# Layer-0 attention: PSUM bank assignment for the value product, and extra TensorE work in the step loop

A Trainium2 kernel in raw Bass, reviewed for correctness before it was run.

## The reference

~~~python
import numpy as np
import jax
import jax.numpy as jnp
def _softmax(x, axis=-1):
    return jax.nn.softmax(x, axis=axis)
def _gelu(x):
    return jax.nn.gelu(x, approximate=True)
def _silu(x):
    return jax.nn.silu(x)
def _sigmoid(x):
    return jax.nn.sigmoid(x)
def _layernorm(x, axis=-1, eps=1e-05):
    m = jnp.mean(x, axis=axis, keepdims=True)
    v = jnp.var(x, axis=axis, keepdims=True)
    return (x - m) / jnp.sqrt(v + eps)
def _scatter_add(tgt, idx, src, axis=0):
    return tgt.at[idx].add(src)
def _segment_sum(src, seg, n):
    return jax.ops.segment_sum(src, seg, n)
kernel_name = 'mk_flamingo_gated_d2_seqx_r4_fe3655'
def setup_inputs(seed: int=0):
    np.random.seed(seed)
    _w = jnp.asarray
    def _rec_inputs():
        import jax
        import jax.numpy as jnp
        _rk = jax.random.key(seed)
        x = -0.0002928 + 1 * jax.random.normal(jax.random.fold_in(_rk, 1), (64, 128, 256), jnp.float32)
        _lenS = 128 - jax.random.randint(jax.random.fold_in(_rk, 7), (64,), 0, max(1, 128 // 4) + 1, jnp.int32)
        _lenS2 = 128 - jax.random.randint(jax.random.fold_in(_rk, 8), (64,), 0, max(1, 128 // 4) + 1, jnp.int32)
        _ctx_1024P = jax.random.normal(jax.random.fold_in(_rk, 11), (64, 16, 256), jnp.float32)
        _ctx_1024c = jax.random.dirichlet(jax.random.fold_in(_rk, 511), 0.3 * jnp.ones((16,), jnp.float32), (64, 128))
        _ctx_1024t = jnp.einsum('bsk,bkd->bsd', _ctx_1024c, _ctx_1024P)
        _ctx_1024t = _ctx_1024t * jax.lax.rsqrt(jnp.mean(jnp.square(_ctx_1024t)) + 1e-12) * 0.953939
        ctx_1024 = -1.39393e-06 + 0.999914 * (_ctx_1024t + 0.3 * jax.random.normal(jax.random.fold_in(_rk, 611), (64, 128, 256), jnp.float32))
        _g = jax.random.normal(jax.random.fold_in(_rk, 9001), (2, 2), jnp.float32)
        _g = jnp.sign(_g) * jnp.maximum(jnp.abs(_g), 1.0) + (_g == 0) * 1.0
        g_xattn = _g[0]
        g_ffn = _g[1]
        return (x, ctx_1024, g_xattn, g_ffn)
    x, ctx_1024, g_xattn, g_ffn = _rec_inputs()
    def _L0_xattn_setup():
        import jax, jax.numpy as jnp
        import numpy as np
        NUM_HEADS = 16
        key = jax.random.key(seed)
        kq, kk, kv = jax.random.split(key, 3)
        b, s, h = (1, 1024, 256)
        q = jax.random.normal(kq, (b, s, h), dtype=jnp.float32)
        k = jax.random.normal(kk, (b, s, h), dtype=jnp.float32)
        v = jax.random.normal(kv, (b, s, h), dtype=jnp.float32)
        return {'q': q, 'k': k, 'v': v}
    _L0_xattn_all = _L0_xattn_setup()
    _L0_xattn_in = {k: v for k, v in _L0_xattn_all.items() if k in ()}
    del _L0_xattn_all
    def _L0_ffn_setup():
        import jax, jax.numpy as jnp
        import numpy as np
        B, S, D_MODEL, D_HIDDEN = (4, 512, 256, 1024)
        def act_quant(x):
            scale = 127.0 / jnp.clip(jnp.max(jnp.abs(x), axis=-1, keepdims=True), 1e-05)
            return jnp.clip(jnp.round(x * scale), -128, 127) / scale
        def weight_quant(w):
            scale = 1.0 / jnp.clip(jnp.mean(jnp.abs(w)), 1e-05)
            return jnp.clip(jnp.round(w * scale), -1, 1) / scale
        def bit_linear(x, w):
            xq = x + jax.lax.stop_gradient(act_quant(x) - x)
            wq = w + jax.lax.stop_gradient(weight_quant(w) - w)
            return jnp.einsum('bsd,hd->bsh', xq, wq)
        def depthwise_conv1d(x_bcl, w, b):
            y = jax.lax.conv_general_dilated(x_bcl, w, window_strides=(1,), padding=[(1, 1)], dimension_numbers=('NCH', 'OIH', 'NCH'), feature_group_count=x_bcl.shape[1])
            return y + b[None, :, None]
        key = jax.random.key(seed)
        ks = jax.random.split(key, 5)
        lim1 = 1.0 / np.sqrt(D_MODEL)
        lim2 = 1.0 / np.sqrt(D_HIDDEN)
        limc = 1.0 / np.sqrt(3.0)
        return {'x': jax.random.normal(ks[0], (B, S, D_MODEL), dtype=jnp.float32), 'w1': jax.random.uniform(ks[1], (D_HIDDEN, D_MODEL), jnp.float32, -lim1, lim1), 'conv_w': jax.random.uniform(ks[2], (D_HIDDEN, 1, 3), jnp.float32, -limc, limc), 'conv_b': jax.random.uniform(ks[3], (D_HIDDEN,), jnp.float32, -limc, limc), 'w2': jax.random.uniform(ks[4], (D_MODEL, D_HIDDEN), jnp.float32, -lim2, lim2)}
    _L0_ffn_all = _L0_ffn_setup()
    _L0_ffn_in = {k: v for k, v in _L0_ffn_all.items() if k in ('w1', 'conv_w', 'conv_b', 'w2')}
    del _L0_ffn_all
    def _L1_xattn_setup():
        import jax, jax.numpy as jnp
        import numpy as np
        BETA = 256
        NUM_HEADS = 16
        NORM = (BETA // NUM_HEADS) ** (-0.5)
        key = jax.random.key(seed)
        ks = jax.random.split(key, 6)
        B, N = (4, 512)
        D_in_q = D_in_k = D_in_v = 256
        D_out_k = D_out_v = 256
        q = jax.random.normal(ks[0], (B, N, D_in_q), dtype=jnp.float32)
        k = jax.random.normal(ks[1], (B, N, D_in_k), dtype=jnp.float32)
        v = jax.random.normal(ks[2], (B, N, D_in_v), dtype=jnp.float32)
        Wq = jax.random.normal(ks[3], (D_out_k, D_in_q), dtype=jnp.float32) * D_in_q ** (-0.5)
        Wk = jax.random.normal(ks[4], (D_out_k, D_in_k), dtype=jnp.float32) * D_in_k ** (-0.5)
        Wv = jax.random.normal(ks[5], (D_out_v, D_in_v), dtype=jnp.float32) * D_in_v ** (-0.5)
        return {'q': q, 'k': k, 'v': v, 'Wq': Wq, 'Wk': Wk, 'Wv': Wv}
    _L1_xattn_all = _L1_xattn_setup()
    _L1_xattn_in = {k: v for k, v in _L1_xattn_all.items() if k in ('Wq', 'Wk', 'Wv')}
    del _L1_xattn_all
    def _L1_ffn_setup():
        import jax, jax.numpy as jnp
        import numpy as np
        H = 256
        I = 128
        E = 8
        TOPK = 2
        NGROUP = 4
        TOPKG = 2
        SCALE = 1.0
        B, S = (4, 256)
        def _gate(xf, gate_weight, bias):
            T = xf.shape[0]
            logits = xf @ gate_weight.T
            scores = jax.nn.sigmoid(logits)
            scores_for_choice = scores + bias[None, :]
            gsz = E // NGROUP
            grp = scores_for_choice.reshape(T, NGROUP, gsz)
            group_scores = jax.lax.top_k(grp, 2)[0].sum(-1)
            _, group_idx = jax.lax.top_k(group_scores, TOPKG)
            rows = jnp.arange(T)[:, None]
            group_mask = jnp.zeros((T, NGROUP), xf.dtype).at[rows, group_idx].set(1.0)
            score_mask = jnp.broadcast_to(group_mask[:, :, None], (T, NGROUP, gsz)).reshape(T, E)
            tmp_scores = jnp.where(score_mask > 0, scores_for_choice, 0.0)
            _, topk_idx = jax.lax.top_k(tmp_scores, TOPK)
            topk_weight = jnp.take_along_axis(scores, topk_idx, axis=1)
            if TOPK > 1:
                topk_weight = topk_weight / (topk_weight.sum(-1, keepdims=True) + 1e-20)
            topk_weight = topk_weight * SCALE
            return (topk_idx, topk_weight)
        key = jax.random.key(seed)
        k0, k1, k2, k3, k4 = jax.random.split(key, 5)
        return {'hidden_states': jax.random.normal(k0, (B, S, H), jnp.float32), 'gate_weight': jax.random.normal(k1, (E, H), jnp.float32) * (1.0 / np.sqrt(H)), 'e_score_correction_bias': jnp.zeros((E,), jnp.float32), 'gate_proj': jax.random.normal(k2, (E, I, H), jnp.float32) * 0.02, 'up_proj': jax.random.normal(k3, (E, I, H), jnp.float32) * 0.02, 'down_proj': jax.random.normal(k4, (E, H, I), jnp.float32) * 0.02}
    _L1_ffn_all = _L1_ffn_setup()
    _L1_ffn_in = {k: v for k, v in _L1_ffn_all.items() if k in ('gate_weight', 'e_score_correction_bias', 'gate_proj', 'up_proj', 'down_proj')}
    del _L1_ffn_all
    return {'x': x, 'ctx_1024': ctx_1024, 'g_xattn': g_xattn, 'g_ffn': g_ffn, 'L0_ffn_w1': _L0_ffn_in['w1'], 'L0_ffn_conv_w': _L0_ffn_in['conv_w'], 'L0_ffn_conv_b': _L0_ffn_in['conv_b'], 'L0_ffn_w2': _L0_ffn_in['w2'], 'L1_xattn_Wq': _L1_xattn_in['Wq'], 'L1_xattn_Wk': _L1_xattn_in['Wk'], 'L1_xattn_Wv': _L1_xattn_in['Wv'], 'L1_ffn_gate_weight': _L1_ffn_in['gate_weight'], 'L1_ffn_e_score_correction_bias': _L1_ffn_in['e_score_correction_bias'], 'L1_ffn_gate_proj': _L1_ffn_in['gate_proj'], 'L1_ffn_up_proj': _L1_ffn_in['up_proj'], 'L1_ffn_down_proj': _L1_ffn_in['down_proj']}
def reference(x, ctx_1024, g_xattn, g_ffn, L0_ffn_w1, L0_ffn_conv_w, L0_ffn_conv_b, L0_ffn_w2, L1_xattn_Wq, L1_xattn_Wk, L1_xattn_Wv, L1_ffn_gate_weight, L1_ffn_e_score_correction_bias, L1_ffn_gate_proj, L1_ffn_up_proj, L1_ffn_down_proj):
    import jax
    import jax.numpy as jnp
    def _L0_xattn_ref(q, k, v):
        import jax, jax.numpy as jnp
        import numpy as np
        NUM_HEADS = 16
        b, s, hd = q.shape
        n = NUM_HEADS
        d = hd // n
        qh = q.reshape(b, s, n, d)
        kh = k.reshape(b, s, n, d)
        vh = v.reshape(b, s, n, d)
        scale = 1.0 / jnp.sqrt(jnp.float32(d))
        scores = jnp.einsum('bqnd,bknd->bnqk', qh, kh) * scale
        probs = jax.nn.softmax(scores, axis=-1)
        out = jnp.einsum('bnqk,bknd->bqnd', probs, vh)
        return out.reshape(b, s, hd)
    def _L0_ffn_ref(x, w1, conv_w, conv_b, w2):
        import jax, jax.numpy as jnp
        import numpy as np
        B, S, D_MODEL, D_HIDDEN = (4, 512, 256, 1024)
        def act_quant(x):
            scale = 127.0 / jnp.clip(jnp.max(jnp.abs(x), axis=-1, keepdims=True), 1e-05)
            return jnp.clip(jnp.round(x * scale), -128, 127) / scale
        def weight_quant(w):
            scale = 1.0 / jnp.clip(jnp.mean(jnp.abs(w)), 1e-05)
            return jnp.clip(jnp.round(w * scale), -1, 1) / scale
        def bit_linear(x, w):
            xq = x + jax.lax.stop_gradient(act_quant(x) - x)
            wq = w + jax.lax.stop_gradient(weight_quant(w) - w)
            return jnp.einsum('bsd,hd->bsh', xq, wq)
        def depthwise_conv1d(x_bcl, w, b):
            y = jax.lax.conv_general_dilated(x_bcl, w, window_strides=(1,), padding=[(1, 1)], dimension_numbers=('NCH', 'OIH', 'NCH'), feature_group_count=x_bcl.shape[1])
            return y + b[None, :, None]
        h = bit_linear(x, w1)
        h = depthwise_conv1d(h.transpose(0, 2, 1), conv_w, conv_b)
        h = h.transpose(0, 2, 1)
        h = jax.nn.silu(h)
        return bit_linear(h, w2)
    def _L1_xattn_ref(q, k, v, Wq, Wk, Wv):
        import jax, jax.numpy as jnp
        import numpy as np
        BETA = 256
        NUM_HEADS = 16
        NORM = (BETA // NUM_HEADS) ** (-0.5)
        qp = jax.nn.relu(jnp.einsum('bnd,od->bno', q, Wq))
        kp = jax.nn.relu(jnp.einsum('bnd,od->bno', k, Wk))
        vp = jax.nn.relu(jnp.einsum('bnd,od->bno', v, Wv))
        B, N, D = qp.shape
        dh = D // NUM_HEADS
        qh = qp.reshape(B, N, NUM_HEADS, dh)
        kh = kp.reshape(B, N, NUM_HEADS, dh)
        vh = vp.reshape(B, N, NUM_HEADS, vp.shape[-1] // NUM_HEADS)
        E = NORM * jnp.einsum('bqhd,bkhd->bhqk', qh, kh)
        A = jax.nn.softmax(E, axis=-1)
        out = jnp.einsum('bhqk,bkhd->bqhd', A, vh)
        return out.reshape(B, N, -1)
    def _L1_ffn_ref(hidden_states, gate_weight, e_score_correction_bias, gate_proj, up_proj, down_proj):
        import jax, jax.numpy as jnp
        import numpy as np
        H = 256
        I = 128
        E = 8
        TOPK = 2
        NGROUP = 4
        TOPKG = 2
        SCALE = 1.0
        B, S = (4, 256)
        def _gate(xf, gate_weight, bias):
            T = xf.shape[0]
            logits = xf @ gate_weight.T
            scores = jax.nn.sigmoid(logits)
            scores_for_choice = scores + bias[None, :]
            gsz = E // NGROUP
            grp = scores_for_choice.reshape(T, NGROUP, gsz)
            group_scores = jax.lax.top_k(grp, 2)[0].sum(-1)
            _, group_idx = jax.lax.top_k(group_scores, TOPKG)
            rows = jnp.arange(T)[:, None]
            group_mask = jnp.zeros((T, NGROUP), xf.dtype).at[rows, group_idx].set(1.0)
            score_mask = jnp.broadcast_to(group_mask[:, :, None], (T, NGROUP, gsz)).reshape(T, E)
            tmp_scores = jnp.where(score_mask > 0, scores_for_choice, 0.0)
            _, topk_idx = jax.lax.top_k(tmp_scores, TOPK)
            topk_weight = jnp.take_along_axis(scores, topk_idx, axis=1)
            if TOPK > 1:
                topk_weight = topk_weight / (topk_weight.sum(-1, keepdims=True) + 1e-20)
            topk_weight = topk_weight * SCALE
            return (topk_idx, topk_weight)
        Bv, Sv, Hv = hidden_states.shape
        xf = hidden_states.reshape(-1, Hv).astype(jnp.float32)
        topk_idx, topk_weight = _gate(xf, gate_weight.astype(jnp.float32), e_score_correction_bias.astype(jnp.float32))
        y = jnp.zeros_like(xf)
        for e in range(E):
            combine_w = jnp.where(topk_idx == e, topk_weight, 0.0).sum(-1)
            g = xf @ gate_proj[e].T
            u = xf @ up_proj[e].T
            o = jax.nn.silu(g) * u @ down_proj[e].T
            y = y + combine_w[:, None] * o
        return y.reshape(Bv, Sv, Hv)
    x = x + jnp.tanh(g_xattn[0]) * _L0_xattn_ref(_layernorm(x, axis=-1), ctx_1024, ctx_1024)
    x = x + jnp.tanh(g_ffn[0]) * _L0_ffn_ref(_layernorm(x, axis=-1), L0_ffn_w1, L0_ffn_conv_w, L0_ffn_conv_b, L0_ffn_w2)
    x = x + jnp.tanh(g_xattn[1]) * _L1_xattn_ref(_layernorm(x, axis=-1), ctx_1024, ctx_1024, L1_xattn_Wq, L1_xattn_Wk, L1_xattn_Wv)
    x = x + jnp.tanh(g_ffn[1]) * _L1_ffn_ref(_layernorm(x, axis=-1), L1_ffn_gate_weight, L1_ffn_e_score_correction_bias, L1_ffn_gate_proj, L1_ffn_up_proj, L1_ffn_down_proj)
    return x
_drawn_inputs = setup_inputs
def setup_inputs(seed=0):
    import zlib
    import numpy as np
    out = dict(_drawn_inputs(seed))
    spreads = {'g_ffn': (-1.0, 0.6), 'L1_ffn_e_score_correction_bias': (0.0, 0.8)}
    factors = {'L1_ffn_gate_weight': 8.0,
     'L1_ffn_gate_proj': 8.0,
     'L1_ffn_up_proj': 8.0,
     'L1_ffn_down_proj': 8.0}
    for name, (base, spread) in spreads.items():
        noise = np.random.default_rng([zlib.crc32(name.encode()), seed]).standard_normal(out[name].shape)
        drawn = base * np.exp(spread * noise) if base else spread * noise
        out[name] = jnp.asarray(drawn.astype(out[name].dtype))
    for name, factor in factors.items():
        out[name] = (out[name] * factor).astype(out[name].dtype)
    return out
~~~

## The kernel before

This version passed the check below.

Parts that the change does not touch are left out, as marked.

~~~python
from contextlib import ExitStack
import concourse.bass as bass
from concourse import mybir
F32 = mybir.dt.float32
F16 = mybir.dt.float16
ALU = mybir.AluOpType
ACT = mybir.ActivationFunctionType
AX = mybir.AxisListType
P = 128
TILES = 64
D = 256
DC = D // P
HEADS = 16
DH = D // HEADS
SLOT = 4 * DH
HG = 4
NG = HEADS // HG
PAIRS = HEADS // 2
UNROLL = 8
HID = 1024
HC = HID // P
GT = 4
GROUPS = TILES // GT
GW = GT * P
EXPERTS = 8
EGROUPS = 4
TOP = 2
WS = 32.0
XS = 64.0
LN_EPS = 1e-5
MAGIC = 12582912.0
# ... lines 32 to 49 left out
def load_stage(nc, io, m, sem):
# ... lines 51 to 59 left out
    with nc.Block() as block:
# ... lines 61 to 76 left out
        def _(pool):
# ... lines 78 to 81 left out
            pool.wait_ge(const_made, 2)
            nc.gpsimd.tensor_copy(m.ident16[:, :], m.ident32[:, :]).then_inc(const_made, 1)
            nc.gpsimd.memset(m.ones32[:, :], 1.0).then_inc(const_made, 1)
            pool.wait_ge(const_made, 4)
# ... lines 86 to 119 left out
def projection_weights(nc, io, m, w_hi, w_lo, psum, sem):
    with ExitStack() as ctx:
        raw = ctx.enter_context(nc.sbuf_tensor("proj_raw", [P, 3, DC, D], F32))
        scaled = ctx.enter_context(nc.sbuf_tensor("proj_scaled", [P, 3, DC, D], F32))
        hi = ctx.enter_context(nc.sbuf_tensor("proj_hi", [P, 3, DC, D], F16))
        lo = ctx.enter_context(nc.sbuf_tensor("proj_lo", [P, 3, DC, D], F16))
# ... lines 126 to 134 left out
        def _(dve):
# ... lines 136 to 139 left out
            for n in range(4):
                dve.wait_ge(turned, n + 1)
                dst = (w_hi, w_lo)[n // 2][:, n % 2, :]
                nc.vector.tensor_copy(dst, psum[n % 2][:, 0:6 * P]).then_inc(copied, 1)
            dve.wait_ge(copied, 4)
        @block.scalar
# ... lines 146 to 149 left out
        def _(pe):
            for n in range(4):
                pe.wait_ge(lo_ok, 1)
                reach(pe, copied, n - 1)
                src = (hi, lo)[n // 2]
                for k in range(6):
                    last = nc.tensor.transpose(psum[n % 2][:, k * P:(k + 1) * P],
                                               src[:, k // 2, k % 2, (n % 2) * P:(n % 2 + 1) * P], m.ident16[:, :])
                last.then_inc(turned, 1)
def attention_stage(nc, io, m, layer, sem_scope):
    L = layer
    scale = WS if layer else 1.0
    TL, SL, EL, VL = (n + L for n in (1, 2, 3, 4))
    last_lag = 1 + VL
    head = UNROLL * (-(-last_lag // UNROLL))
    with ExitStack() as ctx:
        def sem(name):
            return ctx.enter_context(nc.semaphore(f"a{layer}_{name}"))
        def sb(name, shape, dt):
            return ctx.enter_context(nc.sbuf_tensor(f"a{layer}_{name}", shape, dt))
        def bank(name, dt=F32):
            return ctx.enter_context(nc.psum_tensor(f"a{layer}_{name}", [P, 2048 // (4 if dt == F32 else 2)], dt))
        turn = [bank("turn0", F16), bank("turn1", F16)]
        if layer:
            w_hi, w_lo = sb("w_hi", [P, DC, 3 * D], F16), sb("w_lo", [P, DC, 3 * D], F16)
            projection_weights(nc, io, m, w_hi, w_lo, turn, sem)
        score = [bank(f"score{n}") for n in range(1 if layer else 2)]
        score_t = [bank("score_t0"), bank("score_t1")]
        out = [bank(f"out{n}") for n in range(1 if layer else 2)]
        if layer:
            q_ps, kv_ps = bank("q_ps"), bank("kv_ps")
        KR, NR = (2, 1) if layer else (UNROLL, 2)
        q_stack = sb("q_stack", [P, 2, HEADS, 4, DH], F16)
        k_stack = sb("k_stack", [P, KR, HEADS, 4, DH], F16)
        q_turned = sb("q_turned", [P, 4, HEADS // 2, P], F16)
        k_turned = sb("k_turned", [P, 4, HEADS // 2, P], F16)
        normed = sb("normed", [P, NR, D], F32)
        exp32 = sb("exp32", [P, NG, HG * P], F32)
        exp_hi = sb("exp_hi", [P, 2, NG, HG, P], F16)
        exp_lo = sb("exp_lo", [P, 2, NG, HG, P], F16)
        maxes = sb("maxes", [P, HEADS], F32)
        neg_max = sb("neg_max", [P, 2, 2, SLOT], F16)
        neg_max_t = sb("neg_max_t", [P, 2, P], F16)
        spread = sb("spread", [P, PAIRS, P], F16)
        rsum = sb("rsum", [P, HEADS], F32)
        mixed = sb("mixed", [P, HEADS, DH], F32)
        gate = sb("gate", [P, 1], F32)
        if layer:
            split = sb("split", [P, 2, 4, D], F16)
            split_t = sb("split_t", [P, 2, 4 * DC, P], F16)
            v_hi = sb("v_hi", [P, UNROLL, HEADS, DH + 1], F16)
            v_lo = sb("v_lo", [P, UNROLL, HEADS, DH], F16)
        made, nf_ok, qh_ok, ql_ok, kh_ok, kl_ok = (sem(n) for n in ("made", "nf_ok", "qh_ok", "ql_ok", "kh_ok", "kl_ok"))
        q_turn, k_turn, m_turn = sem("q_turn"), sem("k_turn"), sem("m_turn")
        q_copied, k_copied, m_copied = sem("q_copied"), sem("k_copied"), sem("m_copied")
        scores_ok, max_ok, neg_ok = sem("scores_ok"), sem("max_ok"), sem("neg_ok")
        scores_t_ok, exp_ok, exp_lo_ok = sem("scores_t_ok"), sem("exp_ok"), sem("exp_lo_ok")
        values_ok, out_read, fin_ok = sem("values_ok"), sem("out_read"), sem("fin_ok")
        if layer:
            nh_ok, nl_ok, ch_ok, cl_ok = sem("nh_ok"), sem("nl_ok"), sem("ch_ok"), sem("cl_ok")
            s_turn, s_copied, q_proj, kv_proj, vl_ok = sem("s_turn"), sem("s_copied"), sem("q_proj"), sem("kv_proj"), sem("vl_ok")
        with nc.Block() as block:
            @block.vector
            def _(dve):
# ... lines 214 to 219 left out
                if layer:
                    nc.vector.memset(v_hi[:, :, :, DH:DH + 1], 1.0).then_inc(made, 1)
                dve.wait_ge(made, 5 + L)
            @block.gpsimd
            def _(pool):
                nc.gpsimd.memset(spread[:], scale * scale).then_inc(kl_ok, 1)
                pool.wait_ge(kl_ok, 1)
                nc.gpsimd.affine_select(out=spread[:], in_=spread[:], pattern=[[-1, PAIRS], [0, P]],
                                        compare_op=ALU.is_equal, fill=0.0, base=0, channel_multiplier=1).then_inc(kl_ok, 1)
                pool.wait_ge(kl_ok, 2)
                nc.gpsimd.affine_select(out=spread[:], in_=spread[:], pattern=[[-1, PAIRS], [0, P]],
                                        compare_op=ALU.not_equal, fill=scale * scale, base=-SLOT, channel_multiplier=1).then_inc(kl_ok, 1)
                pool.wait_ge(kl_ok, 3)
        KL0 = 3
        with nc.Block() as block:
            heads = lambda ap: ap.rearrange("p (h d) -> p h d", h=HEADS)
            twice = lambda ap: ap.rearrange("p (h a d) -> p h a d", h=HEADS, a=1).broadcast_to([P, HEADS, 2, DH])
            @block.tensor
            def _(pe):
                def turn_maxima(t, u):
                    reach(pe, neg_ok, t + 1)
                    nc.tensor.transpose(score[-1][:, :].bitcast(F16)[:, 0:P], neg_max[:, u % 2, :, :].rearrange("p r n -> p (r n)"),
                                        m.ident16[:, :]).then_inc(m_turn, 1)
                def do_scores(t, u, g, after_turn):
                    if g == 0:
                        reach(pe, k_copied, t + 1)
                    reach(pe, max_ok, t * NG + (g + 1 - len(score)))
                    if g == len(score) - 1 and after_turn:
                        reach(pe, m_copied, t)
                    for k in range(HG):
                        h, half = head_of(g, k)
                        r = SLOT * half
                        last = nc.tensor.matmul(score[g % len(score)][:, k * P:(k + 1) * P], q_turned[r:r + SLOT, u % 4, h // 2, :],
                                                k_turned[r:r + SLOT, u % 4, h // 2, :], start=True, stop=True)
                    last.then_inc(scores_ok, 1)
                def do_scores_t(t, u, g):
                    if g == 0:
                        reach(pe, m_copied, t + 1)
                    reach(pe, exp_ok, t * NG + (g - 1))
                    for k in range(HG):
                        h, half = head_of(g, k)
                        r = SLOT * half
                        dst = score_t[g % 2][:, k * P:(k + 1) * P]
                        nc.tensor.matmul(dst, k_turned[r:r + SLOT, u % 4, h // 2, :], q_turned[r:r + SLOT, u % 4, h // 2, :],
                                         start=True, stop=False)
                        last = nc.tensor.matmul(dst, spread[r:r + SLOT, h // 2, :], neg_max_t[r:r + SLOT, u % 2, :], start=False, stop=True)
                    last.then_inc(scores_t_ok, 1)
                def do_values(t, u, g):
                    reach(pe, exp_lo_ok, t * NG + (g + 1))
                    if g == 0:
                        reach(pe, out_read, t + (1 - len(out)))
                    for k in range(HG):
                        h, _ = head_of(g, k)
                        c = h * (DH + 1)
                        dst = out[u % len(out)]
                        if layer:
                            vh, vl = v_hi[:, u, h, :], v_lo[:, u, h, :]
                        else:
                            one = k_stack[:, u, h, :, :].rearrange("p a d -> p (a d)")
                            vh, vl = one[:, 2 * DH:3 * DH + 1], one[:, DH:2 * DH]
                        nc.tensor.matmul(dst[:, c:c + DH + 1], exp_hi[:, u % 2, g, k, :], vh, start=True, stop=False)
                        nc.tensor.matmul(dst[:, c:c + DH], exp_hi[:, u % 2, g, k, :], vl, start=False, stop=False)
                        last = nc.tensor.matmul(dst[:, c:c + DH + 1], exp_lo[:, u % 2, g, k, :], vh, start=False, stop=True)
                    if g == NG - 1:
                        last.then_inc(values_ok, 1)
                def turn_stack(dst, stack, signal):
                    for n in range(PAIRS):
                        last = nc.tensor.transpose(dst[:, n * P:(n + 1) * P], stack[:, 2 * n:2 * n + 2, :, :].rearrange("p h a d -> p (h a d)"),
                                                   m.ident16[:, :])
                    last.then_inc(signal, 1)
                def turn_q(i, t, u):
                    reach(pe, ql_ok, t + 1)
                    if layer and inside(i - 1, TILES):
                        reach(pe, s_copied, i)
                    else:
                        reach(pe, q_copied, t)
                    turn_stack(turn[0], q_stack[:, u % 2, :, :, :], q_turn)
                def turn_k(t, u):
                    reach(pe, kl_ok, t + (1 + KL0))
                    reach(pe, k_copied, t)
                    turn_stack(turn[1], k_stack[:, u % KR, :, :, :], k_turn)
                if layer:
                    parts = ((0, w_hi), (0, w_lo), (2, w_hi))
                    def project(dst, first, cols, u, source, signal):
                        for n, (part, w) in enumerate(parts):
                            for c in range(DC):
                                last = nc.tensor.matmul(dst[:, 0:cols], split_t[:, u % 2, (part + source) * DC + c, :],
                                                        w[:, c, first:first + cols], start=(n == 0 and c == 0), stop=(n == 2 and c == DC - 1))
                        last.then_inc(signal, 1)
                def step(i, u):
                    run_turn, run_scores, run_exps, run_values = (inside(i - lag, TILES) for lag in (TL, SL, EL, VL))
                    run_project = layer and inside(i - 1, TILES)
                    uT, uS, uE, uV = ((u - lag) % UNROLL for lag in (TL, SL, EL, VL))
                    if run_exps:
                        turn_maxima(i - EL, uE)
                    if run_project:
                        reach(pe, s_copied, i)
                        reach(pe, ql_ok, i - 1)
                        project(q_ps, 0, D, (u - 1) % UNROLL, 0, q_proj)
                    for g in range(NG):
                        if run_scores:
                            do_scores(i - SL, uS, g, run_exps)
                        if g == 1 and run_turn:
                            turn_q(i, i - TL, uT)
                        if g == 2 and run_project:
                            reach(pe, vl_ok, i - 1)
                            project(kv_ps, D, 2 * D, (u - 1) % UNROLL, 1, kv_proj)
                        if run_values and g == 3:
                            for values_g in range(NG):
                                do_values(i - VL, uV, values_g)
                        if g == 3 and layer and inside(i, TILES):
                            reach(pe, nl_ok, i + 1)
                            reach(pe, cl_ok, i + 1)
                            if run_turn:
                                reach(pe, q_copied, i - (TL - 1))
                            else:
                                reach(pe, s_copied, i)
                            for n in range(4 * DC):
                                last = nc.tensor.transpose(turn[0][:, n * P:(n + 1) * P],
                                                           split[:, u % 2, n // DC, (n % DC) * P:(n % DC + 1) * P], m.ident16[:, :])
                            last.then_inc(s_turn, 1)
                        if run_exps:
                            do_scores_t(i - EL, uE, g)
                        if g == (1 if layer else 2) and run_turn:
                            turn_k(i - TL, uT)
                run_steps(pe, step, UNROLL, head, TILES, last_lag)
            @block.vector
            def _(dve):
                def take_max(t, g):
                    reach(dve, scores_ok, t * NG + (g + 1))
                    nc.vector.tensor_reduce(maxes[:, g * HG:(g + 1) * HG],
                                            score[g % len(score)][:, :].rearrange("p (h k) -> p h k", h=HG),
                                            AX.X, ALU.max).then_inc(max_ok, 1)
                def step(i, u):
                    run_stats = inside(i - 1 - VL, TILES)
                    run_front, run_project = inside(i, TILES), layer and inside(i - 1, TILES)
                    run_turn, run_scores, run_exps, run_values = (inside(i - lag, TILES) for lag in (TL, SL, EL, VL))
                    uT, uS, uE, uV = ((u - lag) % UNROLL for lag in (TL, SL, EL, VL))
                    if run_exps:
                        reach(dve, m_turn, i - (EL - 1))
                        nc.vector.tensor_copy(neg_max_t[:, uE % 2, :], score[-1][:, :].bitcast(F16)[:, 0:P]).then_inc(m_copied, 1)
                    if run_stats:
                        t = i - (1 + VL)
                        reach(dve, out_read, t + 1)
                        nc.vector.scalar_tensor_tensor(out=m.x[:, t, :], in0=mixed[:].rearrange("p h d -> p (h d)"), scalar=gate[:, 0:1],
                                                       in1=m.x[:, t, :], op0=ALU.mult, op1=ALU.add).then_inc(fin_ok, 1)
                    if run_front:
                        if layer:
                            reach(dve, nh_ok, i)
                            reach(dve, nl_ok, i)
                        else:
                            reach(dve, qh_ok, i - 1)
                            reach(dve, ql_ok, i - 1)
# ... lines 373 to 379 left out
                    if layer and inside(i - 2, TILES):
# ... lines 381 to 383 left out
                        nc.vector.scalar_tensor_tensor(out=v_lo[:, (u - 2) % UNROLL, :, :], in0=heads(kv_ps[:, D:2 * D]), scalar=0.0,
                                                       in1=v_hi[:, (u - 2) % UNROLL, :, 0:DH], op0=ALU.max, op1=ALU.subtract).then_inc(vl_ok, 1)
                    if run_project:
                        reach(dve, qh_ok, i)
# ... lines 388 to 395 left out
                        nc.vector.tensor_copy(q_turned[:, uT % 4, :, :], turn[0][:, :].rearrange("p (n k) -> p n k", k=P)).then_inc(q_copied, 1)
                    if run_front:
                        if layer:
                            reach(dve, nh_ok, i + 1)
                            nc.vector.tensor_tensor(split[:, u % 2, 2, :], normed[:, u % NR, :], split[:, u % 2, 0, :],
                                                    ALU.subtract).then_inc(nl_ok, 1)
                        else:
                            reach(dve, qh_ok, i + 1)
                            nc.vector.tensor_tensor(q_stack[:, u % 2, :, 2, :], heads(normed[:, u % NR, :]), q_stack[:, u % 2, :, 0, :],
                                                    ALU.subtract).then_inc(ql_ok, 1)
                    if run_scores:
                        take_max(i - SL, 2)
                    if run_turn:
                        reach(dve, k_turn, i - (TL - 1))
                        nc.vector.tensor_copy(k_turned[:, uT % 4, :, :], turn[1][:, :].rearrange("p (n k) -> p n k", k=P)).then_inc(k_copied, 1)
                    if run_scores:
                        take_max(i - SL, 3)
                        reach(dve, max_ok, (i - SL) * NG + NG)
                        nc.vector.tensor_scalar(neg_max[:, uS % 2, :, 0:PAIRS].rearrange("p r (a k) -> p r a k", k=HG),
                                                maxes[:, :].rearrange("p (a r k) -> p r a k", r=2, k=HG), -1.0 / (scale * scale), None,
                                                ALU.mult).then_inc(neg_ok, 1)
                    if layer and run_front:
                        reach(dve, s_turn, i + 1)
                        nc.vector.tensor_copy(split_t[:, u % 2, :, :], turn[0][:, :].rearrange("p (n k) -> p n k", k=P)).then_inc(s_copied, 1)
                    if run_values:
                        t = i - VL
                        reach(dve, values_ok, t + 1)
                        sums = out[uV % len(out)][:, 0:HEADS * (DH + 1)].rearrange("p (h d) -> p h d", h=HEADS)
                        nc.vector.reciprocal(rsum[:, :], sums[:, :, DH]).then_inc(fin_ok, 1)
                        reach(dve, fin_ok, t * 3 + 1)
                        nc.vector.tensor_tensor(mixed[:], sums[:, :, 0:DH], rsum[:, :, None].broadcast_to([P, HEADS, DH]),
                                                ALU.mult).then_inc(out_read, 1)
                run_steps(dve, step, UNROLL, head, TILES, last_lag)
            @block.scalar
            def _(act):
                nc.scalar.preload_act_table(ACT.Exp)
                def do_exp(t, u, g):
                    reach(act, scores_t_ok, t * NG + (g + 1))
                    if g == 0:
                        reach(act, values_ok, t - 1)
                    reach(act, exp_lo_ok, t * NG + (g - NG + 1))
                    nc.scalar.activation(exp32[:, g, :], score_t[g % 2][:, :], ACT.Exp, scale=DH ** -0.5 / (scale * scale))
                    nc.scalar.activation(exp_hi[:, u % 2, g, :, :].rearrange("p h q -> p (h q)"), score_t[g % 2][:, :],
                                         ACT.Exp, scale=DH ** -0.5 / (scale * scale)).then_inc(exp_ok, 1)
                def step(i, u):
                    run_exps = inside(i - EL, TILES)
                    uE = (u - EL) % UNROLL
                    if inside(i, TILES):
                        if layer:
                            reach(act, s_turn, i - 1)
                            nc.scalar.activation(split[:, u % 2, 1, :], m.ctx[:, i, :], ACT.Copy).then_inc(ch_ok, 1)
                        else:
                            reach(act, values_ok, i - 7)
                            nc.scalar.activation(k_stack[:, u, :, 0:3:2, :], twice(m.ctx[:, i, :]), ACT.Copy).then_inc(kh_ok, 1)
                    if layer and inside(i - 1, TILES):
# ... lines 451 to 455 left out
                    if inside(i, TILES):
                        reach(act, nf_ok, i + 1)
                        if layer:
                            nc.scalar.activation(split[:, u % 2, 0, :], normed[:, u % NR, :], ACT.Copy).then_inc(nh_ok, 1)
                        else:
                            reach(act, q_turn, i - 1)
                            nc.scalar.activation(q_stack[:, u % 2, :, 0:2, :], twice(normed[:, u % NR, :]), ACT.Copy).then_inc(qh_ok, 1)
# ... lines 463 to 465 left out
                    if layer and inside(i - 1, TILES):
                        reach(act, kv_proj, i)
                        nc.scalar.activation(k_stack[:, (u - 1) % 2, :, 0:3:2, :], twice(kv_ps[:, 0:D]), ACT.Relu)
                        reach(act, values_ok, i - 7)
                        nc.scalar.activation(v_hi[:, (u - 1) % UNROLL, :, 0:DH], heads(kv_ps[:, D:2 * D]), ACT.Relu).then_inc(kh_ok, 1)
                    if run_exps:
                        do_exp(i - EL, uE, 3)
                run_steps(act, step, UNROLL, head, TILES, last_lag)
            @block.gpsimd
            def _(pool):
                def step(i, u):
                    uE = (u - EL) % UNROLL
                    if inside(i, TILES):
                        if layer:
                            reach(pool, ch_ok, i + 1)
                            nc.gpsimd.tensor_tensor(split[:, u % 2, 3, :], m.ctx[:, i, :], split[:, u % 2, 1, :],
                                                    ALU.subtract).then_inc(cl_ok, 1)
                        else:
                            reach(pool, kh_ok, i + 1)
                            nc.gpsimd.tensor_tensor(k_stack[:, u, :, 1, :], heads(m.ctx[:, i, :]), k_stack[:, u, :, 0, :],
# ... lines 486 to 493 left out
def bitnet_stage(nc, io, m):
    lag, head = 3, 4
    with ExitStack() as ctx:
        def sem(name):
            return ctx.enter_context(nc.semaphore(f"b_{name}"))
        def sb(name, shape, dt=F32):
            return ctx.enter_context(nc.sbuf_tensor(f"b_{name}", shape, dt))
        def bank(name, dt=F32):
            return ctx.enter_context(nc.psum_tensor(f"b_{name}", [P, 2048 // (4 if dt == F32 else 2)], dt))
        turn = [bank("turn0", F16), bank("turn1", F16)]
        hid = [bank("hid0"), bank("hid1")]
        out = [bank("out0"), bank("out1")]
        peaks, spread_ps = bank("peaks"), bank("spread_ps")
        w1t = sb("w1t", [P, DC, HID], F16)
        w2t = sb("w2t", [P, HC, D], F16)
# ... lines 509 to 513 left out
        with ExitStack() as prep:
            raw = [prep.enter_context(nc.sbuf_tensor(f"b_raw{n}", [P, 2048], F32)) for n in range(2)]
            scaled = [prep.enter_context(nc.sbuf_tensor(f"b_scaled{n}", [P, 2048], F32)) for n in range(2)]
            tern = [prep.enter_context(nc.sbuf_tensor(f"b_tern{n}", [P, 2048], F16)) for n in range(2)]
            rows = prep.enter_context(nc.sbuf_tensor("b_rows", [P, 2], F32))
            inverse = prep.enter_context(nc.sbuf_tensor("b_inverse", [P, 2], F32))
# ... lines 520 to 531 left out
            def _(pe):
                pe.wait_ge(rows_ok, 2)
                nc.tensor.matmul(peaks[:, 0:2], m.ones32[:, :], rows[:, :], start=True, stop=True).then_inc(total_ok, 1)
                pe.wait_ge(chain, 13)
                for n in range(4):
                    reach(pe, copied, n - 1)
                    for k in range(8):
                        q = (n % 2) * 8 + k
                        a, b = (q % HC, q // HC) if n < 2 else (q % DC, q // DC)
                        width = D if n < 2 else HID
                        last = nc.tensor.transpose(turn[n % 2][:, k * P:(k + 1) * P],
                                                   tern[n // 2][:, a * width + b * P:a * width + (b + 1) * P], m.ident16[:, :])
                    last.then_inc(turned, 1)
            @block.vector
            def _(dve):
# ... lines 547 to 551 left out
                dve.wait_ge(w1_in, 16)
                nc.vector.tensor_reduce(rows[:, 0:1], raw[0][:], AX.X, ALU.add, apply_absolute_value=True).then_inc(rows_ok, 1)
                dve.wait_ge(w_in, 16)
                nc.vector.tensor_reduce(rows[:, 1:2], raw[1][:], AX.X, ALU.add, apply_absolute_value=True).then_inc(rows_ok, 1)
                dve.wait_ge(total_ok, 1)
                then(nc.vector.tensor_scalar(weight_mean[:], peaks[:, 0:2], 1.0 / (HID * D), 1e-5, ALU.mult, ALU.max))
# ... lines 558 to 568 left out
                for n in range(4):
                    dve.wait_ge(turned, n + 1)
                    dst = w1t[:, n % 2, :] if n < 2 else w2t[:, 4 * (n % 2):4 * (n % 2) + 4, :].rearrange("p c d -> p (c d)")
                    nc.vector.tensor_copy(dst, turn[n % 2][:, :]).then_inc(copied, 1)
                dve.wait_ge(copied, 4)
        normed = sb("normed", [P, GT, D])
# ... lines 575 to 584 left out
        POOL_CHUNKS = 4
        ROUND_ORDER = (4, 5, 0, 6, 1, 7, 2, 3)
        SPREAD_AT = 3
# ... lines 588 to 592 left out
        with nc.Block() as block:
            @block.tensor
            def _(pe):
# ... lines 596 to 605 left out
                def second_product(t, half):
# ... lines 607 to 609 left out
                    for n in range(half * HC // 2, (half + 1) * HC // 2):
                        c = ROUND_ORDER[n]
                        for k in range(GT):
                            last = nc.tensor.matmul(out[k // 2][:, (k % 2) * D:(k % 2 + 1) * D], ints[:, c, k * P:(k + 1) * P], w2t[:, c, :],
                                                    start=(n == 0 and k % 2 == 0), stop=(n == HC - 1), skip_group_check=True)
                    if half == 1:
                        last.then_inc(out_ok, 1)
                def step(j, u):
                    for c in range(HC):
# ... lines 619 to 625 left out
                        if c == SPREAD_AT and inside(j - 2, GROUPS):
                            reach(pe, diag_ok, j - 1)
                            nc.tensor.matmul(spread_ps[:, :], m.ones32[:, :], diagonal[:].rearrange("p t k -> p (t k)"),
                                             start=True, stop=True).then_inc(spread_ok, 1)
                    if inside(j - 2, GROUPS):
                        second_product(j - 2, 0)
                    if inside(j, GROUPS):
                        reach(pe, hi_ok, j + 1)
                        reach(pe, lo_ok, j + 1)
                        for d in range(DC):
                            reach(pe, t_copied, 2 * j + (d - 1))
                            for part in range(2):
                                for k in range(GT):
                                    n = part * GT + k
                                    last = nc.tensor.transpose(turn[d][:, n * P:(n + 1) * P], x_parts[:, part, k, d * P:(d + 1) * P], m.ident16[:, :])
                            last.then_inc(t_turn, 1)
                    if inside(j - 2, GROUPS):
# ... lines 643 to 645 left out
            def _(dve):
                def convolve(t, u, c):
                    reach(dve, tap_l, t * HC + (c + 1))
                    dst = hidden[:, u % 2, c, :].rearrange("p (t k) -> p t k", k=P)[:, :, 0:P - 1]
                    nc.vector.scalar_tensor_tensor(out=dst, in0=hid[c % 2][:, :].rearrange("p (t k) -> p t k", k=P)[:, :, 1:P],
                                                   scalar=taps[:, c, 2:3], in1=dst, op0=ALU.mult, op1=ALU.add).then_inc(tap_r, 1)
                def largest(t, u, half):
                    last = half == 1
                    reach(dve, hidden_ok, t * HC + (HC if last else HC // 2))
                    dst = peak_half if last else peak_t
                    src = hidden[:, u % 2, half * HC // 2:(half + 1) * HC // 2, :].rearrange("p c k -> p k c")
                    nc.vector.tensor_reduce(dst[:, :], src, AX.X, ALU.max, apply_absolute_value=True).then_inc(peak_ok, 1)
                    if last:
                        reach(dve, peak_ok, t * 3 + 2)
# ... lines 660 to 664 left out
                def round_hidden(t, u, n):
                    c = ROUND_ORDER[n]
                    if c < POOL_CHUNKS:
                        reach(dve, pool_mult, t * POOL_CHUNKS + (c + 1))
                    else:
                        reach(dve, mult_ok, t * (HC - POOL_CHUNKS) + (c - POOL_CHUNKS + 1))
                    if n == 0:
# ... lines 672 to 687 left out
                def quantise(j, part):
# ... lines 689 to 694 left out
                    if part == 1:
                        reach(dve, norm_ok, j + 1)
                        nc.vector.tensor_reduce(peak_in[:], normed[:], AX.X, ALU.max, apply_absolute_value=True).then_inc(in_ok, 1)
                    if part == 2:
                        reach(dve, in_ok, j * 4 + 1)
# ... lines 700 to 779 left out
            def _(pool):
                def step(j, u):
                    for c in range(HC):
                        if inside(j - 1, GROUPS):
                            n = (j - 1) * HC + c
                            reach(pool, tap_l, n + 1)
                            reach(pool, tap_r, n + 1)
                            dst = hidden[:, (u - 1) % 2, c, :].rearrange("p (t k) -> p t k", k=P)[:, :, 1:P]
                            nc.gpsimd.tensor_tensor(dst, dst, shifted[:, c % 2, :].rearrange("p (t k) -> p t k", k=P)[:, :, 0:P - 1],
                                                    ALU.add).then_inc(conv_ok, 1)
# ... lines 790 to 798 left out
def expert_stage(nc, io, m):
    lag, head = 2, 2
    with ExitStack() as ctx:
        def sem(name):
            return ctx.enter_context(nc.semaphore(f"e_{name}"))
        def sb(name, shape, dt=F32):
            return ctx.enter_context(nc.sbuf_tensor(f"e_{name}", shape, dt))
        def bank(name, dt=F32):
            return ctx.enter_context(nc.psum_tensor(f"e_{name}", [P, 2048 // (4 if dt == F32 else 2)], dt))
# ... lines 808 to 818 left out
        with ExitStack() as prep:
            raw = [prep.enter_context(nc.sbuf_tensor(f"e_raw{n}", [P, EXPERTS, D], F32)) for n in range(3)]
            hi = prep.enter_context(nc.sbuf_tensor("e_hi", [P, EXPERTS, D], F16))
            lo = prep.enter_context(nc.sbuf_tensor("e_lo", [P, EXPERTS, D], F16))
            raw_r = prep.enter_context(nc.sbuf_tensor("e_raw_r", [P, DC, EXPERTS], F32))
# ... lines 824 to 862 left out
            def _(dve):
                for n in range(3):
                    dve.wait_ge(loaded[n], 16 if n < 2 else 32)
                    nc.vector.tensor_scalar(raw[n][:], raw[n][:], WS, None, ALU.mult).then_inc(scaled_ok, 1)
                dve.wait_ge(loaded[3], 48)
# ... lines 868 to 871 left out
                for n in range(3):
# ... lines 873 to 875 left out
                    for k in range(4):
# ... lines 877 to 882 left out
                        src = turn[k % 2][:, :] if n < 2 else turn[k % 2][:, :].rearrange("p (e k) -> p e k", k=P)
                        nc.vector.tensor_copy(dst, src).then_inc(copied, 1)
                dve.wait_ge(copied, 12)
                dve.wait_ge(route_ok, 3)
# ... lines 887 to 917 left out
        CH = 18
        with nc.Block() as block:
            @block.sync
            def _(sp):
                view = io["out"].rearrange("b s d -> s b d")
                def step(j, u):
                    if inside(j - 2, GROUPS):
                        t = j - 2
                        reach(sp, fin_ok, t + 1)
                        sp.dma_start(view[:, (t * GT):(t * GT) + GT, :] if isinstance(t, int) else view[:, bass.ds(t * GT, GT), :],
                                     m.x[:, (t * GT):(t * GT) + GT, :] if isinstance(t, int) else m.x[:, bass.ds(t * GT, GT), :]).then_inc(stored, 16)
                run_steps(sp, step, 2, head, GROUPS, lag)
                sp.wait_ge(stored, 16 * GROUPS)
            @block.tensor
            def _(pe):
                terms = ((0, 0), (0, 1), (1, 0))
                def product(dst, w, u, e):
                    for n, (part, wpart) in enumerate(terms):
                        for d in range(DC):
# ... lines 937 to 977 left out
                def step(j, u):
                    for e in range(EXPERTS):
                        if inside(j - 1, GROUPS):
# ... lines 981 to 989 left out
                            reach(pe, act3_ok, n)
                            nc.tensor.matmul(weight_ps[:, :], select[:, e, :], w_turned[:, (u - 1) % 2, :], start=True, stop=True).then_inc(weight_ok, 1)
                        if inside(j, GROUPS):
                            if e == 1:
# ... lines 994 to 1121 left out
def build_program(nc, io):
    with ExitStack() as ctx:
        m = Shared()
        def sb(name, shape, dt=F32):
            return ctx.enter_context(nc.sbuf_tensor(name, shape, dt))
        def sem(name):
            return ctx.enter_context(nc.semaphore(name))
# ... lines 1129 to 1137 left out
        with ExitStack() as held:
            m.ctx = held.enter_context(nc.sbuf_tensor("ctx", [P, TILES, D], F32))
# ... lines 1140 to 1151 left out
_INS = ["x", "ctx_1024", "g_xattn", "g_ffn", "L0_ffn_w1", "L0_ffn_conv_w", "L0_ffn_conv_b", "L0_ffn_w2",
        "L1_xattn_Wq", "L1_xattn_Wk", "L1_xattn_Wv", "L1_ffn_gate_weight", "L1_ffn_e_score_correction_bias",
        "L1_ffn_gate_proj", "L1_ffn_up_proj", "L1_ffn_down_proj"]
def kernel(**inputs):
# ... lines 1156 to 1161 left out
    for name in _INS:
        a = np.ascontiguousarray(inputs[name])
        arrays[f"in_{name}"] = a
        io[name] = nc.dram_tensor(f"in_{name}", a.shape, mb.dt.from_np(a.dtype), kind="ExternalInput").ap()
    io["out"] = nc.dram_tensor("out", (TILES, P, D), mb.dt.float32, kind="ExternalOutput").ap()
# ... lines 1167 to 1170 left out
~~~

## The change

TensorE's clock drops when the array sits idle, and in the layer-0 attention pipeline it waits often on the other engines. The change has both layers use one `out` bank for the value product. In layer 0 the bank this frees becomes a scratch target, `unread`. In each layer-0 step, `keep_busy` then issues four full-width matmuls from constants into that bank, so the array stays active while results are computed as before.

~~~diff
--- before.py
+++ after.py
@@ -174,11 +174,13 @@
             w_hi, w_lo = sb("w_hi", [P, DC, 3 * D], F16), sb("w_lo", [P, DC, 3 * D], F16)
             projection_weights(nc, io, m, w_hi, w_lo, turn, sem)
         score = [bank(f"score{n}") for n in range(1 if layer else 2)]
         score_t = [bank("score_t0"), bank("score_t1")]
-        out = [bank(f"out{n}") for n in range(1 if layer else 2)]
+        out = bank("out")
         if layer:
             q_ps, kv_ps = bank("q_ps"), bank("kv_ps")
+        else:
+            unread = bank("unread")
         KR, NR = (2, 1) if layer else (UNROLL, 2)
         q_stack = sb("q_stack", [P, 2, HEADS, 4, DH], F16)
         k_stack = sb("k_stack", [P, KR, HEADS, 4, DH], F16)
         q_turned = sb("q_turned", [P, 4, HEADS // 2, P], F16)
@@ -266,13 +268,13 @@
                     last.then_inc(scores_t_ok, 1)
                 def do_values(t, u, g):
                     reach(pe, exp_lo_ok, t * NG + (g + 1))
                     if g == 0:
-                        reach(pe, out_read, t + (1 - len(out)))
+                        reach(pe, out_read, t)
                     for k in range(HG):
                         h, _ = head_of(g, k)
                         c = h * (DH + 1)
-                        dst = out[u % len(out)]
+                        dst = out
                         if layer:
                             vh, vl = v_hi[:, u, h, :], v_lo[:, u, h, :]
                         else:
                             one = k_stack[:, u, h, :, :].rearrange("p a d -> p (a d)")
@@ -305,8 +307,11 @@
                             for c in range(DC):
                                 last = nc.tensor.matmul(dst[:, 0:cols], split_t[:, u % 2, (part + source) * DC + c, :],
                                                         w[:, c, first:first + cols], start=(n == 0 and c == 0), stop=(n == 2 and c == DC - 1))
                         last.then_inc(signal, 1)
+                def keep_busy():
+                    for n in range(2):
+                        nc.tensor.matmul(unread[:, :], m.ident16[:, :], spread[:, 0:HG, :].rearrange("p n k -> p (n k)"), start=True, stop=True)
                 def step(i, u):
                     run_turn, run_scores, run_exps, run_values = (inside(i - lag, TILES) for lag in (TL, SL, EL, VL))
                     run_project = layer and inside(i - 1, TILES)
                     uT, uS, uE, uV = ((u - lag) % UNROLL for lag in (TL, SL, EL, VL))
@@ -316,8 +321,10 @@
                         reach(pe, s_copied, i)
                         reach(pe, ql_ok, i - 1)
                         project(q_ps, 0, D, (u - 1) % UNROLL, 0, q_proj)
                     for g in range(NG):
+                        if not layer and g % 2 == 0:
+                            keep_busy()
                         if run_scores:
                             do_scores(i - SL, uS, g, run_exps)
                         if g == 1 and run_turn:
                             turn_q(i, i - TL, uT)
@@ -419,9 +426,9 @@
                         nc.vector.tensor_copy(split_t[:, u % 2, :, :], turn[0][:, :].rearrange("p (n k) -> p n k", k=P)).then_inc(s_copied, 1)
                     if run_values:
                         t = i - VL
                         reach(dve, values_ok, t + 1)
-                        sums = out[uV % len(out)][:, 0:HEADS * (DH + 1)].rearrange("p (h d) -> p h d", h=HEADS)
+                        sums = out[:, 0:HEADS * (DH + 1)].rearrange("p (h d) -> p h d", h=HEADS)
                         nc.vector.reciprocal(rsum[:, :], sums[:, :, DH]).then_inc(fin_ok, 1)
                         reach(dve, fin_ok, t * 3 + 1)
                         nc.vector.tensor_tensor(mixed[:], sums[:, :, 0:DH], rsum[:, :, None].broadcast_to([P, HEADS, DH]),
                                                 ALU.mult).then_inc(out_read, 1)
~~~

## The check

The check is the build for the chip, then a run in the instruction-level simulator with its race detector on. The run must end, and the outputs must be finite and agree with the reference within bounds. The ways it can end:

A. it passes
B. a data race: two accesses to the same memory (SBUF, PSUM or DRAM) that nothing orders, a PSUM bank conflict among them
C. a semaphore race: a wait that different increments can meet, or an increment or clear that is not ordered with a wait and can change what the wait sees
D. deadlock or hang: instructions wait on each other for ever, whether the build finds the cycle, the simulator stops, or the run times out
E. NaN or inf turns up in an output or on the way
F. wrong values: finite, but they differ from the reference by more than the check allows
G. a read of memory that was never written or still holds another tile's data, or an access out of bounds
H. the build refuses the kernel: no space, an operand or instruction that the hardware rules do not allow, or a check of the builder such as low-precision accumulation
I. the chip stops the program with an error

## The review, before the run

**Single `out` bank, layer 0 (most consequential).** PE writes it in `do_values`; DVE reads it in the reciprocal and in the `mixed` multiply. The old wait, `t + (1 - len(out))`, was t-1 for two banks. The new `reach(pe, out_read, t)` is the value layer 1 already used with one bank.
- `out_read` rises once per tile, on the `mixed` multiply. That multiply follows `reach(dve, fin_ok, t * 3 + 1)`, so the reciprocal has finished reading too. Count t therefore means tiles 0..t-1 are fully read, and tile 0 needs nothing.
- Both users now index the same bank: `dst = out` and `sums = out[:, 0:HEADS * (DH + 1)]`, which is 272 of 512 columns. No visible `out[...]` list index remains.

**Deadlock from the tighter wait.** Layer 0 has TL, SL, EL, VL = 1, 2, 3, 4.
- At step i, PE needs `out_read >= i-4`, which DVE produces at the end of step i-1. DVE needs only `values_ok >= i-4` there, issued by PE in step i-1.
- PE's `turn_maxima(i - EL)` already waits for `neg_ok` from DVE step i-1, and only the value block follows that increment in DVE's step.
- While scores run, `do_scores` at g=3 also waits for `take_max(.., 1)` of DVE step i, which lies after step i-1's multiply. The new wait therefore bites only in the tail, where it still points backwards.
- ACT's waits on `values_ok` (t-1 and i-7) stay satisfied by earlier PE steps.

**Bank count.** Layer 0 holds turn 2, score 2, score_t 2, out 1 and unread 1, which is 8. Layer 1 holds 2+1+2+1+2 = 8. Neither exceeds the previous total.

**`keep_busy` operands.**
- `m.ident16` is [128,128] F16. `spread[:, 0:HG, :]` flattens to [128,512] F16. `unread` is [128,512] F32, exactly one bank.
- `spread` is fully written by the memset and two `affine_select` calls. `pool.wait_ge(kl_ok, 3)` closes that block before the main block starts, and `do_scores_t` already relies on this.
- `ident16` is closed by `pool.wait_ge(const_made, 4)` in the load stage. Step 0 may therefore run `keep_busy` with no wait of its own. All values are finite.

**`unread` itself.** Only PE touches it. Each matmul has `start=True, stop=True`, so no accumulation group stays open. The Trainium skill's PSUM page limits the clearing of written-bits to the bank being written, so no other bank's sums are affected. Repeated writes are PE after PE. The Trainium skill's TensorE page has matmuls completing in program order, and `last.then_inc` after groups of four already depends on that.

**Least trusted place: the end of the stage.** `last_lag` is 5, so step 68 on PE holds only four `keep_busy` matmuls, and nothing increments a semaphore after them. They could still be reading `spread` and writing `unread` when the block closes.
- PSUM: in the same allocation order `unread` becomes bitnet's `spread_ps`. PE writes that first, and `spread_ok` comes from that later PE matmul.
- SBUF: `spread` sits about 64.6 KB above the stage base. Bitnet's prep buffers (w1t, w2t, raw, scaled, tern) reach roughly 49 KB plus small tiles. By the time the main block reuses higher addresses, PE has raised `total_ok` and DVE has waited on it.
- The block exit should order the engines as well. DVE's last `m.x` update likewise has no visible wait before it.

**Rest.** `keep_busy` is guarded by `not layer`, so the undefined `unread` in layer 1 is never evaluated. `uV` is merely unused on DVE now. No arithmetic feeding an output changes. The cost is about 276 extra matmuls over 69 steps.

Chances: A 91%, B 4%, C 1%, D 1%, E 0.5%, F 1%, G 0.5%, H 1%, I 0%.

Forecast: A

## The result

The version passed the check.

## Why

The run shows only that the version passed with the race detector on. What follows is read from the printed code; the slips named are not run.

**One `out` bank in layer 0.** PE writes it in `do_values`. DVE reads it in the reciprocal and in the multiply into `mixed`. Only the multiply raises `out_read`, once per tile, and it stands behind `reach(dve, fin_ok, t * 3 + 1)`, which waits for the reciprocal. So `reach(pe, out_read, t)` lets PE overwrite the bank only after tiles 0 to t-1 have been read in full. With two banks the formula gave t-1; with one it gives t, the value layer 1 had already.

Keeping t-1 would have been the natural slip. Take `inside(n, TILES)` as 0 <= n < 64.
- With VL = 4, values run at steps 4 to 67. With EL = 3, `do_scores_t` runs at steps 3 to 66.
- In a step, `do_scores_t` for g = 0 precedes the value block at g = 3. It waits for `m_copied` at t + 1, which is raised by the first visible DVE instruction of the same step, behind the previous step's multiply in DVE order.
- Up to step 66 program order therefore already puts the multiply first. At step 67 (tile 63) that wait is gone, and only `out_read` visibly keeps PE off tile 62's sums.

A wait one too low could thus have hidden until the last value trip. Whether the detector accepts a later DVE increment as proof of an earlier read is not shown.

**Why the tighter wait does not deadlock.** In layer 0, PE at step i needs the multiply of tile i-5, which DVE does in step i-1. That multiply needs `values_ok` at i-4, raised by PE in step i-1. The first wait points back to an earlier DVE step, and the second to code that PE has already issued.

**Bank count.** Layer 0 has 2 turn, 2 score, 2 score_t, 1 out and 1 unread: eight. Layer 1 has 2, 1, 2, 1 and 2: also eight. Keeping two `out` banks beside `unread`, or allocating `unread` in layer 1 as well, makes nine where the memory has eight.

**The scratch matmuls.** The output is [128, 512] F32, one bank. Each matmul has `start=True, stop=True`, and no other engine touches `unread`. The Trainium skill's PSUM page limits what a starting matmul clears to its own bank, so the bits of `out`, `score` and `score_t` are left alone. Aimed at `out` instead, the same matmuls could have overwritten value sums not yet read. The operands are finite: an identity, and zeros and ones in `spread`, since `scale` is 1.0 in layer 0.

**First read of `spread`.** `keep_busy` stands at g = 0 of step 0, before any PE wait on `kl_ok`. The order comes from `pool.wait_ge(kl_ok, 3)` at the end of the set-up block and from the block's close. Without that final wait the order would have rested on the block's close alone.

**Not settled.** The bodies of `run_steps` and `reach` are left out. So is the third increment per tile that the count `t * 3 + 1` on `fin_ok` assumes; two are printed. What a closing block does to matmuls that signal nothing is visible only through the pass. No timing is printed, so whether the extra matmuls help is unknown.

## On a chip

The pass says nothing about speed: the Trainium skill's TensorE page ties the array's clock to recent activity, but whether four extra matmuls per step keep it high was not run. PE and DVE now share one `out` bank in layer 0, and by the skill's PSUM page an overlap there is a hardware error, so a chip run leans on `values_ok` ahead of DVE's reads and, at step 67 with no other visible wait, on `reach(pe, out_read, t)` ahead of PE's next writes.

## The review in hindsight

The forecast was right. The deciding step was the count on `out_read`: one increment per tile, placed after both reads, against a wait of t. The bank count of eight and the private `unread` bank closed the other large risks.

One argument was weaker than it looked. For the first read of `spread` the review says "`do_scores_t` already relies on this", meaning the closing of the set-up block. It does not rest on that alone. Before the first `do_scores_t` at step 3, PE has gone through `turn_k` at step 1, whose `reach(pe, kl_ok, t + (1 + KL0))` asks for 4 and so covers all three set-up increments. `keep_busy` at step 0 comes before any such wait, so the change added a dependence on the block boundary that the old read of `spread` did not need. The conclusion held, but the precedent was not one.

The remark that the new wait "bites only in the tail" was sound and could have been sharper. The wait on `m_copied` in `do_scores_t` covers every step up to 66, which leaves step 67 as the one trip where `out_read` visibly adds an order.

## What to carry to other kernels

When a double-buffered PSUM bank becomes single, recompute the reuse wait from the number of banks, check that the signal follows the last read, and follow it into the last trips, where other waits drop out. When new work is put at the head of a pipeline, look for the wait that covers each operand at that point; a later reader may have been protected by a wait the new one precedes. Check who else uses the bank that filler matmuls write, since a starting matmul overwrites its output and clears the written-bits of its bank in the quadrants it writes.
